# A change to a kernel

A Trainium2 kernel in raw Bass. Each change is traced through the code before it is run; then its result is given, and at the end why.

## The inputs

From the reference program:

~~~python
kernel_name = 'mk_flamingo_gated_d2_seqx_r4_a01b9a'
~~~

The reference program's inputs, by name, type and shape:

~~~text
x: float32 [4, 512, 256]
ctx_1024: float32 [4, 512, 256]
mask_BxS2_bf1: bool [4, 512]
mask_Bx1xSxS2_if1: int32 [4, 1, 512, 512]
g_xattn: float32 [2]
g_ffn: float32 [2]
L0_xattn_Wq: float32 [256, 256]
L0_xattn_bq: float32 [256]
L0_xattn_Wk: float32 [256, 256]
L0_xattn_bk: float32 [256]
L0_xattn_Wv: float32 [256, 256]
L0_xattn_bv: float32 [256]
L0_xattn_Wp: float32 [256, 256]
L0_xattn_bp: float32 [256]
L0_ffn_w1: float32 [1024, 256]
L0_ffn_b1: float32 [1024]
L0_ffn_w2: float32 [256, 1024]
L0_ffn_b2: float32 [256]
L1_xattn_W_q: float32 [256, 256]
L1_xattn_b_q: float32 [256]
L1_xattn_W_k: float32 [256, 256]
L1_xattn_b_k: float32 [256]
L1_xattn_W_v: float32 [256, 256]
L1_xattn_b_v: float32 [256]
L1_xattn_W_o: float32 [256, 256]
L1_xattn_b_o: float32 [256]
L1_ffn_w_router: float32 [8, 256]
L1_ffn_w1_stack: float32 [8, 256, 256]
L1_ffn_w2_stack: float32 [8, 256, 256]
L1_ffn_ws1: float32 [512, 256]
L1_ffn_ws2: float32 [256, 512]
~~~

## The kernel

This version passes the check below. Parts that the changes do not touch are left out, as marked.

~~~python
from contextlib import ExitStack
import numpy as np
# ... lines 3 to 8 stand in the diff
U16 = mybir.dt.uint16
U8 = mybir.dt.uint8
ALU = mybir.AluOpType
ACT = mybir.ActivationFunctionType
AX = mybir.AxisListType
P = 128
B, S, D = 4, 512, 256
HEADS, HD = 16, 16
NT = S // P
KT = D // P
# ... lines 19 to 25 stand in the diff
SCALE = HD ** -0.5
VW = HD + 1
PARTS = 6 * HD
MAX_K = PARTS + 1
ST_K = MAX_K + 3
Q_PART = [0, 1, 2, 0, 1, 0]
K_PART = [0, 0, 0, 1, 1, 2]
ITEMS = 4
FILLS = (6 + 6 + 1, 6 + 6)
CONSTS = 8
LN_LINKS, GATE_LINKS = 21, 20
# ... lines 37 to 47 stand in the diff
            7: [("D", 0), ("H", 1)], 8: [("D", 1)], 9: [("J", 2)], 10: [("J", 3)],
            11: [("H", 2)], 12: [("D", 2), ("H", 3)], 13: [("D", 3)]}
    if rot:
        for at, k in ((5, 0), (6, 1), (10, 2), (11, 3)):
# ... lines 52 to 91 left out
def bass_flamingo(nc, d, out):
    ctx = ExitStack()
    with ctx:
        def sb(name, shape, dt=F32):
            return ctx.enter_context(nc.sbuf_tensor(name, shape, dt))
# ... lines 97 to 152 stand in the diff
        const_in = sem("const_in")
        w_in = sem("w_in")
        const_ok = sem("const_ok")
        gate_ok = sem("gate_ok")
        chain = sem("dve_chain")
        ln_done = sem("ln_done")
        a_filled, a_drained = sem("a_filled"), sem("a_drained")
        b_filled, b_drained = sem("b_filled"), sem("b_drained")
        ctxk_in, ctxv_in = sem("ctxk_in"), sem("ctxv_in")
        hi_done, mid_done = sem("hi_done"), sem("mid_done")
        rest_done, split_done = sem("rest_done"), sem("split_done")
        spill = [sem(f"spill{i}") for i in range(ITEMS)]
        slot_in = [[sem(f"slot_in{i}{h}") for h in range(2)] for i in range(2)]
        maxrow_in = [sem(f"maxrow_in{i}") for i in range(2)]
        maskrow = sem("maskrow")
        mrow_in = sem("mrow_in")
        max_filled, max_drained = sem("max_filled"), sem("max_drained")
        st_filled, exp_done = sem("st_filled"), sem("exp_done")
        pv_done, heads_out = sem("pv_done"), sem("heads_out")
        v_ready = sem("v_ready")
        m_split = sem("m_split")
        key_ok = sem("key_ok")
        x_upd = sem("x_upd")
        mstage_in = sem("mstage_in")
        m_stage_free = sem("m_stage_free")
        rows_in = sem("rows_in")
        out_done = sem("out_done")
        m_ready = sem("m_ready")
# ... lines 181 to 183 left out
        b_order = {e: j + 1 for j, e in enumerate(e for e in plan if e[1] in ("R", "V", "M", "OT", "OP") or e[1:4:2] == ("C", 4))}
        A_END, B_END = [], []
        for l in range(2):
            A_END.append(max(v for e, v in a_order.items() if e[0] == l))
            B_END.append(max(v for e, v in b_order.items() if e[0] == l))
        scratch = nc.dram_tensor("qk_parts", [2 * B * ITEMS, 8, HD, 3, S], BF16, kind="Internal").ap()
# ... lines 190 to 233 stand in the diff
            def load(dst, src, s):
                sp.dma_start(dst, src).then_inc(s, 16)
            def load_weights(l):
                if l:
                    sp.wait_ge(b_drained, B_END[0])
                    sp.wait_ge(x_upd, 2 * B)
# ... lines 240 to 264 left out
            def spill_parts(g, k):
                sp.wait_ge(split_done, ITEMS * g + k + 1)
# ... lines 267 to 306 left out
            for l in range(2):
                if l:
                    load_weights(1)
                    mask_load(0, 0)
                    sp.wait_ge(ff[0]["x_done"], 2 * B)
# ... lines 312 to 329 left out
                        fill_max_rows(g, k)
                    if kind == "V" and k == 1 and n + 1 < B:
                        ctx_v_load(l, n + 1)
# ... lines 333 to 349 stand in the diff
                             x[:, bass.ds(n * NT, NT), :]).then_inc(out_done, 16)
# ... lines 351 to 356 stand in the diff
            pool.tensor_copy(ident_b[:, :], ident[:, :]).then_inc(const_ok, 1)
            def attention(l):
                for _, kind, n, k in plans[l]:
                    g = batch(l, n)
                    item = ITEMS * g + k
                    if kind == "H":
# ... lines 363 to 367 left out
                        pool.tensor_tensor(rest[:, :], src, parts[:, k, 0, :], ALU.subtract).then_inc(rest_done, 1)
                    if kind == "D":
                        pool.wait_ge(mid_done, item + 1)
                        pool.wait_ge(rest_done, item + 1)
# ... lines 372 to 386 stand in the diff
            act.wait_ge(const_in, 16 * CONSTS)
            act.activation(tanhg[:, :], gates[:, :], ACT.Tanh).then_inc(gate_ok, 1)
            def attention(l):
                for e in plans[l]:
                    _, kind, n, k = e
                    g = batch(l, n)
                    if kind == "T":
                        act.wait_ge(a_filled, a_order[e])
                        act.copy(xnT[:, k, :], ps[:, A_BANK, :]).then_inc(a_drained, 1)
                    if kind == "J":
                        act.wait_ge(a_filled, a_order[e])
                        if g:
                            act.wait_ge(split_done, ITEMS * (g - 1) + k + 1)
                        act.activation(f[:, k, :], ps[:, A_BANK, :], ACT.Identity,
                                       bias=bqk[:, l, k:k + 1]).then_inc(a_drained, 1)
                    if kind == "STEP":
                        G = STEPS * g + k
                        for j in range(4):
# ... lines 405 to 408 left out
                            act.activation(probs[:, G % 2, j, :], ps[:, ST_BANK[o % 3], :], ACT.Exp,
                                           scale=SCALE).then_inc(exp_done, 1)
                    if kind == "E":
# ... lines 412 to 415 left out
                        act.copy(o_heads[:, k % 2, :], ps[:, PV_BANK, :]).then_inc(heads_out, 1)
                    if kind == "OF":
                        act.wait_ge(a_filled, a_order[e])
                        if g:
# ... lines 420 to 472 stand in the diff
                if a_order[e] > 1:
                    pe.wait_ge(a_drained, a_order[e] - 1)
                return ps[:, A_BANK, :]
# ... lines 476 to 488 left out
            def scores(l, g, s, j):
# ... lines 490 to 497 left out
                mm = pe.matmul(ps[:, ST_BANK[o % 3], :], k_op[0:ST_K, sl, h, kt * P:(kt + 1) * P],
                               q_op[0:ST_K, sl, h, :], start=True, stop=(l == 0))
                if l:
                    mm = pe.matmul(ps[:, ST_BANK[o % 3], :], ident_b[:, :], m_add_k[:, g % 3, kt, :],
                                   start=False, stop=True)
                mm.then_inc(st_filled, 1)
            def value_product(g, s):
# ... lines 505 to 510 left out
                for j in range(4):
                    mm = pe.matmul(ps[32 * j:32 * j + VW, PV_BANK, :], values[:, g % 2, kt, 4 * (s // 4) + j, :],
                                   probs[:, G % 2, j, :], start=(kt == 0), stop=(kt == 3))
                mm.then_inc(pv_done, 1)
            def attention(l):
                for e in plans[l]:
                    _, kind, n, k = e
                    g = batch(l, n)
                    if kind == "T":
                        bank = bank_a(e)
                        pe.wait_ge(ln_done, g + 1)
                        for t in range(NT):
                            mm = pe.transpose(bank[:, t * P:(t + 1) * P], xn[:, t, k * P:(k + 1) * P], ident[:, :])
                        mm.then_inc(a_filled, 1)
                    if kind == "C" and k == 4:
                        bank = bank_b(e)
                        pe.wait_ge(m_stage_free, 4 * n + 4)
                        for t in range(NT):
                            mm = pe.matmul(bank, ones_b[:, :], m_on[:, t, :], start=(t == 0), stop=(t == NT - 1))
# ... lines 530 to 553 left out
                    if kind == "V":
                        bank = bank_b(e)
                        pe.wait_ge(ctxv_in, 16 * (g + 1))
                        for t in range(2):
                            tok = (2 * k + t) * P
                            for c in range(KT):
                                mm = pe.matmul(bank[:, t * D:(t + 1) * D], ctx_v[:, c, tok:tok + P],
# ... lines 561 to 582 left out
                    if kind == "OT":
                        bank = bank_b(e)
                        pe.wait_ge(heads_out, 4 * g + k + 1)
                        for t in range(NT):
                            mm = pe.transpose(bank[:, t * P:(t + 1) * P], o_heads[:, k % 2, t * P:(t + 1) * P],
                                              ident[:, :])
                        mm.then_inc(b_filled, 1)
                    if kind == "OF":
                        bank = bank_a(e)
                        pe.wait_ge(b_drained, b_order[(l, "OT", n, 3)])
                        for t in range(NT):
                            mm = pe.transpose(bank[:, t * P:(t + 1) * P], o_tok[:, t, k * P:(k + 1) * P], ident[:, :])
                        mm.then_inc(a_filled, 1)
                    if kind == "OP":
                        bank = bank_b(e)
                        pe.wait_ge(a_drained, a_order[(l, "OF", n, 1)])
                        for t in range(2):
                            tok = (2 * k + t) * P
                            for c in range(KT):
                                mm = pe.matmul(bank[:, t * D:(t + 1) * D], o_feat[:, c, tok:tok + P],
                                               w_att[:, 3, c, :], start=(c == 0), stop=(c == KT - 1))
                        mm.then_inc(b_filled, 1)
# ... lines 605 to 610 left out
            def tokens(s, n):
                pe.wait_ge(s["ln"], n * 1 + 1)
                for k in range(KT):
                    pe.wait_ge(s["t_drained"], 1 + n * KT + k)
                    for t in range(NT):
                        mm = pe.transpose(ps[:, T_BANK, t * P:(t + 1) * P], xn[:, t, k * P:(k + 1) * P], ident[:, :])
                    mm.then_inc(s["t_filled"], 1)
            def up0(n):
                s = ff[0]
                pe.wait_ge(s["t_drained"], 1 + n * KT + KT)
# ... lines 621 to 639 stand in the diff
            pe.wait_ge(const_ok, 3)
# ... lines 641 to 652 stand in the diff
                tokens(s, n + 1)
                down0(n)
            up0(B - 1)
            down0(B - 1)
            pe.wait_ge(s["u_drained"], 1 + HT * B)
            pe.wait_ge(s["d_drained"], 1 + 2 * B)
            pe.wait_ge(s["t_drained"], 1 + KT * B)
            attention(1)
            leave_attention(1)
            s = ff[1]
            def route(n):
                pe.wait_ge(s["t_drained"], 1 + n * KT + KT)
# ... lines 665 to 694 stand in the diff
                for e in range(1, UNITS):
                    up1(n, e)
                    down1(n, e - 1)
                if not last:
                    tokens(s, n + 1)
                    route(n + 1)
                down1(n, UNITS - 1)
# ... lines 702 to 705 left out
        def _(dve):
            links = [0]
            def link(ins):
                links[0] += 1
                ins.then_inc(chain, 1)
                dve.wait_ge(chain, links[0])
            def stand():
                dve.sem_inc(stood, 1)
            def layer_norm(rows, count):
                for t in range(NT):
                    last = dve.bn_stats(stats[:, t, :], rows[:, t, :])
                count(last)
                stand()
                for t in range(NT):
                    last = dve.bn_aggr(mv[:, t, :], stats[:, t, :])
# ... lines 721 to 731 left out
                for t in range(NT):
                    last = dve.tensor_scalar(xn[:, t, :], rows[:, t, :], mv[:, t, 0:1], nw[:, 1, t:t + 1],
                                             ALU.subtract, ALU.mult)
                return last
            def attention(l):
                for e in plans[l]:
# ... lines 738 to 825 left out
                    if kind == "OP":
# ... lines 827 to 831 left out
                        for t in range(2):
                            r = n * NT + 2 * k + t
                            gt = tok_gate[:, r:r + 1] if l == 0 else tanhg[:, 1:2]
                            last = dve.scalar_tensor_tensor(x[:, r, :], upd[:, t, :], gt, x[:, r, :], ALU.mult, ALU.add)
# ... lines 836 to 843 left out
            def mask_piece(e, n, k):
# ... lines 845 to 851 left out
                if k == 1:
# ... lines 853 to 855 left out
                    for t in range(NT):
                        last = dve.tensor_scalar(m_add_q[:, n % 2, t, :], m_on[:, t, :], -1.0, row_any[:, 1, t:t + 1],
                                                 ALU.add, ALU.mult)
                    link(last)
                if k == 4:
                    dve.wait_ge(b_filled, b_order[e])
                    dve.tensor_scalar(any_bc, ps[:, B_BANK, :], 1.0, None, ALU.min).then_inc(b_drained, 1)
                    dve.wait_ge(b_drained, b_order[e])
                    link(dve.tensor_scalar(any_big, any_bc, BIG, None, ALU.mult))
                    for t in range(NT):
                        last = dve.scalar_tensor_tensor(m_add_k[:, (B + n) % 3, t, :], m_on[:, t, :], -1.0, any_big,
                                                        ALU.add, ALU.mult)
                    last.then_inc(m_ready, 1)
# ... lines 869 to 872 left out
            def row_max(l, q, qt):
# ... lines 874 to 881 left out
                if l == 0:
                    dve.tensor_reduce(to, bank, AX.X, ALU.max).then_inc(max_drained, 1)
                else:
                    dve.wait_ge(max_drained, o)
                    dve.tensor_tensor_reduce(junk, bank, m_add_q[:, (g - B) % 2, qt, :], 1.0, LOWEST,
                                             ALU.add, ALU.max, to).then_inc(max_drained, 1)
# ... lines 888 to 891 left out
            link(dve.tensor_copy(key_on[:, :], km8[:, :]))
            dve.wait_ge(gate_ok, 1)
            link(dve.tensor_scalar(tok_gate[:, :], key_on[:, :], tanhg[:, 0:1], None, ALU.mult))
            attention(0)
            def ff_norm(s, l, n, count):
# ... lines 897 to 911 stand in the diff
                    made[0] += 1
                    ins.then_inc(sem_, 1)
                    dve.wait_ge(sem_, n * per + made[0])
                return count
            def output0(n, count):
                for half in range(2):
                    dve.wait_ge(s["d_filled"], 1 + n * 2 + half + 1)
                    dve.tensor_tensor(upd[:, :, :], ps[:, D_BANK[half], :].rearrange("p (t n) -> p t n", t=2),
                                      alpha2[:, :].unsqueeze(1).to_broadcast([P, 2, D]), ALU.mult).then_inc(s["d_drained"], 1)
                    dve.wait_ge(s["d_drained"], 1 + n * 2 + half + 1)
                    count(dve.tensor_tensor(upd[:, :, :], upd[:, :, :], b2_bc[:, :].unsqueeze(1).to_broadcast([P, 2, D]),
                                            ALU.add))
                    rows = x[:, bass.ds(n * NT + 2 * half, 2), :]
                    dve.scalar_tensor_tensor(rows, upd[:, :, :], tanhg[:, 2:3], rows, ALU.mult,
                                             ALU.add).then_inc(s["x_done"], 1)
                    dve.wait_ge(s["x_done"], n * 2 + half + 1)
            PER0 = LN_LINKS + 2
# ... lines 929 to 934 stand in the diff
            s = ff[1]
            def gating(n, count):
                dve.wait_ge(s["r_filled"], n * 1 + 1)
                count(dve.tensor_copy(logit[:, :, :], ps[:, R_BANK, 0:NT * EXPERTS].rearrange("p (t n) -> p t n", t=NT)))
                stand()
                for t in range(NT):
                    last = dve.max(top[:, t, :], logit[:, t, :])
                count(last)
                stand()
                for t in range(NT):
                    last = dve.max_index(top_i[:, t, :], top[:, t, :], logit[:, t, :])
                count(last)
                count(dve.tensor_copy(top_f[:, :, :], top_i[:, :, 0:2]))
                dve.tensor_tensor(g_w[:, :, 0:1], top[:, :, 1:2], top[:, :, 0:1], ALU.subtract).then_inc(s["g_diff"], 1)
                dve.wait_ge(s["g_exp"], n * 1 + 1)
                count(dve.tensor_scalar(g_w[:, :, 2:3], g_w[:, :, 1:2], 1.0, None, ALU.add))
                count(dve.reciprocal(g_w[:, :, 2:3], g_w[:, :, 2:3]))
                count(dve.tensor_scalar(g_w[:, :, 2:3], g_w[:, :, 2:3], tanhg[:, 3:4], None, ALU.mult))
                count(dve.tensor_tensor(g_w[:, :, 3:4], g_w[:, :, 1:2], g_w[:, :, 2:3], ALU.mult))
# ... lines 954 to 961 stand in the diff
                for half in range(2):
                    u = 2 * e + half
                    dve.wait_ge(s["d_filled"], 1 + n * 2 * UNITS + u + 1)
                    dve.wait_ge(s["d_drained"], 1 + n * 2 * UNITS + u)
                    for t in range(2):
                        rows = x[:, bass.ds(n * NT + 2 * half + t, 1), :]
# ... lines 968 to 986 stand in the diff
    angle = np.concatenate([angle, angle], axis=1)
    rot = np.zeros((P, P), np.float32)
    for m in range(P):
        low = m % HD < HD // 2
        rot[m + HD // 2 if low else m - HD // 2, m] = -1.0 if low else 1.0
    return {
        "ident": np.eye(P, dtype=np.float32), "rot": rot,
        "cosT": np.tile(np.cos(angle).T, (P // HD, 1)).astype(np.float32),
        "sinT": np.tile(np.sin(angle).T, (P // HD, 1)).astype(np.float32),
# ... lines 996 to 1001 stand in the diff
           L1_xattn_W_q, L1_xattn_b_q, L1_xattn_W_k, L1_xattn_b_k, L1_xattn_W_v, L1_xattn_b_v, L1_xattn_W_o, L1_xattn_b_o,
           L1_ffn_w_router, L1_ffn_w1_stack, L1_ffn_w2_stack, L1_ffn_ws1, L1_ffn_ws2):
    import concourse.bacc as bacc
    from concourse.bass_utils import run_bass_kernel_spmd
    A = np.asarray
    key_mask = A(mask_BxS2_bf1).view(np.uint8)
    pair_mask = A(mask_Bx1xSxS2_if1)[:, 0]
    arrays = {
# ... lines 1010 to 1012 left out
        "l0_wq": A(L0_xattn_Wq).T, "l0_wk": A(L0_xattn_Wk).T, "l0_wv": A(L0_xattn_Wv).T, "l0_wo": A(L0_xattn_Wp).T,
        "l0_bqk": np.concatenate([A(L0_xattn_bk).reshape(KT, P), A(L0_xattn_bq).reshape(KT, P)]).T,
        "l0_bv": A(L0_xattn_bv), "l0_bo": A(L0_xattn_bp),
        "l1_wq": A(L1_xattn_W_q), "l1_wk": A(L1_xattn_W_k), "l1_wv": A(L1_xattn_W_v), "l1_wo": A(L1_xattn_W_o),
# ... lines 1017 to 1024 stand in the diff
    nc = bacc.Bacc("TRN2", target_bir_lowering=False, num_devices=1)
    d = {name: nc.dram_tensor(f"in_{name}", a.shape, mybir.dt.from_np(a.dtype), kind="ExternalInput").ap()
         for name, a in arrays.items()}
    out = nc.dram_tensor("out", [B, S, D], F32, kind="ExternalOutput").ap()
# ... lines 1029 to 1031 left out
~~~

## The check

Each version is built for the chip and then run in the instruction-level simulator with its race detector on. The run must end, and the outputs must be finite and agree with the reference within bounds. A version can fail by a data race, a semaphore race, a deadlock, NaN or inf, wrong values, a read of memory that it has not written, or a refusal by the build. The simulator fills memory that was never written with NaN and refuses most reads of bytes that still belong to an earlier tile.

## Change 1, to the kernel above

~~~diff
--- before.py
+++ after.py
@@ -3,6 +3,7 @@
 import concourse.bass as bass
 from concourse import mybir
 F32 = mybir.dt.float32
+F32R = mybir.dt.float32r
 BF16 = mybir.dt.bfloat16
 I32 = mybir.dt.int32
 U32 = mybir.dt.uint32
@@ -19,7 +20,9 @@
 HID = 1024
 HT = HID // P
 EXPERTS, EF, SF = 8, 256, 512
-UNITS = EXPERTS + 1
+SHARED = SF // EF
+UNITS = SHARED + EXPERTS
+UT = EF // P
 EPS = 1e-5
 BIG = 1e30
 LOWEST = -3e38
@@ -37,11 +40,6 @@
 LAG = 6
 EARLY = 10
 STEPS = 16
-def unit_tiles(e):
-    return (SF if e == 0 else EF) // P
-def unit_start(e):
-    return sum(unit_tiles(j) for j in range(e))
-TILES = unit_start(UNITS)
 def plan_layer(masked):
     rot = not masked
     prep = {2: [("LN", 0)], 3: [("T", 0), ("T", 1)], 4: [("J", 0)], 5: [("J", 1)], 6: [("H", 0)],
@@ -97,56 +95,99 @@
         def sem(name):
             return ctx.enter_context(nc.semaphore(name))
         x = sb("x_tok", [P, B * NT, D])
+        xn = sb("xn", [P, NT, D])
+        v_tmp = sb("v_tmp", [P, 2, D])
+        upd = v_tmp
+        junk = v_tmp[:, 0, :].bitcast(BF16)
+        ident = sb("ident", [P, P])
+        ident_b = sb("ident_b", [P, P], BF16)
+        ones_b = sb("ones_b", [P, P], BF16)
+        ones_f = sb("ones_f", [P, HEADS])
+        gates = sb("gates", [P, 4])
+        tanhg = sb("tanhg", [P, 4])
+        km8 = sb("km8", [P, B * NT], U8)
+        key_on = sb("key_on", [P, B * NT])
+        tok_gate = sb("tok_gate", [P, B * NT])
+        stats = sb("stats", [P, NT, 6])
+        mv = sb("mv", [P, NT, 2])
+        nw = sb("nw", [P, 4, NT])
+        alpha1 = sb("alpha1", [P, HT])
+        b1_col = sb("b1_col", [P, HT])
+        w_rt = sb("w_rt", [P, KT, EXPERTS])
+        logit = sb("logit", [P, NT, EXPERTS])
+        top = sb("top", [P, NT, 8])
+        top_i = sb("top_i", [P, NT, 8], U32)
+        top_f = sb("top_f", [P, NT, 2])
+        g_w = sb("g_w", [P, NT, 4])
+        hot = sb("hot", [P, 2, EXPERTS])
+        gate = sb("gate", [P, NT, UNITS])
+        iota_e = sb("iota_e", [P, EXPERTS])
+        with ExitStack() as stack:
+            def over(name, shape, dt=F32):
+                return stack.enter_context(nc.sbuf_tensor(name, shape, dt))
+            xT_hi = over("xT_hi", [P, KT, S], F32R)
+            xT_lo = over("xT_lo", [P, KT, S], F32R)
+            w1_s = over("w1_sign", [P, KT, HID], F32R)
+            w2_s = over("w2_sign", [P, HT, D], F32R)
+            w1_f = over("w1_float", [P, KT, HID])
+            w1_n = over("w1_natural", [P, HT, D])
+            w2_f = over("w2_float", [P, HT, D])
+            alpha2 = over("alpha2", [P, D])
+            b2_bc = over("b2_bc", [P, D])
+        with ExitStack() as stack:
+            def over(name, shape, dt=F32):
+                return stack.enter_context(nc.sbuf_tensor(name, shape, dt))
+            we_f = over("we_float", [P, UNITS, 2, UT * D])
+            xT = over("xT", [P, KT, S])
+            xT_hi1 = over("xT_hi1", [P, KT, S], F32R)
+            xT_lo1 = over("xT_lo1", [P, KT, S], F32R)
+            raw1 = over("raw1", [P, 4, S])
         big = sb("operands", [P, 2 * 2 * HEADS * S], BF16)
         q_op = big[:, 0:2 * HEADS * S].rearrange("p (s h n) -> p s h n", s=2, h=HEADS)
         k_op = big[:, 2 * HEADS * S:].rearrange("p (s h n) -> p s h n", s=2, h=HEADS)
-        probs = sb("probs", [P, 2, 4, S])
-        parts = sb("parts", [P, ITEMS, 3, S], BF16)
-        ctx_k = sb("ctx_k", [P, KT, S])
-        ctx_v = sb("ctx_v", [P, KT, S])
-        xn = sb("xn", [P, NT, D])
-        xnT = sb("xnT", [P, KT, S])
-        f = sb("f", [P, ITEMS, S])
-        rotated = sb("rotated", [P, S])
-        rest = sb("rest", [P, S])
-        values = sb("values", [P, 2, NT, HEADS, VW])
-        v_tmp = sb("v_tmp", [P, 2, D])
-        o_tok = sb("o_tok", [P, NT, D])
-        o_heads = sb("o_heads", [P, 2, S])
-        o_feat = sb("o_feat", [P, KT, S])
+        with ExitStack() as stack:
+            def over(name, shape, dt=F32):
+                return stack.enter_context(nc.sbuf_tensor(name, shape, dt))
+            we = over("we_parts", [P, UNITS, 2, 2, UT * D], F32R)
+            hid1 = over("hid1", [P, 2, 2, UT, S], F32R)
         w_att = sb("w_att", [P, 4, KT, D])
         bqk = sb("bqk", [P, 2, ITEMS])
         bv_bc = sb("bv_bc", [P, D])
         bo_bc = sb("bo_bc", [P, D])
         tables = sb("tables", [P, 2, S])
         cos_t, sin_t = tables[:, 0, :], tables[:, 1, :]
+        any_bc, any_big = tables[:, 0, :], tables[:, 1, :]
         rot_m = sb("rot_m", [P, P])
-        ident = sb("ident", [P, P])
-        ident_b = sb("ident_b", [P, P], BF16)
-        ones_b = sb("ones_b", [P, P], BF16)
-        gates = sb("gates", [P, 4])
-        tanhg = sb("tanhg", [P, 4])
-        km8 = sb("km8", [P, B * NT], U8)
-        key_on = sb("key_on", [P, B * NT])
-        tok_gate = sb("tok_gate", [P, B * NT])
+        parts = sb("parts", [P, ITEMS, 3, S], BF16)
+        ctx_k = sb("ctx_k", [P, KT, S])
+        ctx_v = sb("ctx_v", [P, KT, S])
+        xnT = sb("xnT", [P, KT, S])
+        f = sb("f", [P, ITEMS, S])
+        rotated = sb("rotated", [P, S])
+        rest = sb("rest", [P, S])
         mrow8 = sb("mrow8", [1, S], U8)
         mask_row = sb("mask_row", [1, S], BF16)
-        stats = sb("stats", [P, NT, 6])
-        mv = sb("mv", [P, NT, 2])
-        nw = sb("nw", [P, 4, NT])
+        m_stage = sb("m_stage", [P, 2, S], I32)
+        rot_tmp = m_stage[:, 0, :].bitcast(F32)
+        m_on = sb("m_on", [P, NT, S], BF16)
+        m_add_q = sb("m_add_q", [P, 2, NT, S], BF16)
+        row_any = sb("row_any", [P, 2, NT])
+        with ExitStack() as stack:
+            def over(name, shape, dt=F32):
+                return stack.enter_context(nc.sbuf_tensor(name, shape, dt))
+            raw0 = over("raw0", [P, 4, S])
+            hid0_hi = over("hid0_hi", [P, HT, S], F32R)
+            hid0_lo = over("hid0_lo", [P, HT, S], F32R)
+        probs = sb("probs", [P, 2, 4, S])
+        values = sb("values", [P, 2, NT, HEADS, VW])
+        m_add_k = sb("m_add_k", [P, 3, NT, S], BF16)
+        o_tok = sb("o_tok", [P, NT, D])
+        o_heads = sb("o_heads", [P, 2, S])
+        o_feat = sb("o_feat", [P, KT, S])
         max_q = sb("max_q", [P, HEADS * NT])
         m_rest = sb("m_rest", [4 * NT, 2, P])
         m_parts = sb("m_parts", [4 * NT, 2, 3, P], BF16)
         rec = sb("rec", [P, NT, 4])
-        upd = v_tmp
-        m_stage = sb("m_stage", [P, 2, S], I32)
-        rot_tmp = m_stage[:, 0, :].bitcast(F32)
-        m_on = sb("m_on", [P, NT, S], BF16)
-        m_add_q = sb("m_add_q", [P, 2, NT, S], BF16)
-        m_add_k = sb("m_add_k", [P, 3, NT, S], BF16)
-        row_any = sb("row_any", [P, 2, NT])
-        any_bc, any_big = tables[:, 0, :], tables[:, 1, :]
-        junk = v_tmp[:, 0, :].bitcast(BF16)
         ps = ctx.enter_context(nc.psum_tensor("ps", [P, 8, S], F32))
         ST_BANK, MAX_BANK, PV_BANK, A_BANK, B_BANK = (0, 1, 2), (3, 4), 5, 6, 7
         x_in = [sem(f"x_in{n}") for n in range(B)]
@@ -190,44 +231,28 @@
         def batch(l, n):
             return l * B + n
         ff = [dict((k, sem(f"ff{l}_{k}")) for k in (
-            "ln", "t_filled", "t_drained", "u_filled", "u_drained", "h_ready", "d_filled", "d_drained",
-            "w_in", "w_ok", "r_filled", "g_diff", "g_exp", "gate", "x_done")) for l in range(2)]
-        FROM_ONE = {"pe": ("t_filled", "d_filled"), "act": ("t_drained", "u_drained"), "dve": ("d_drained", "gate")}
+            "ln",
+            "t_filled",
+            "t_hi", "t_drained",
+            "u_filled",
+            "u_drained",
+            "squared",
+            "h_hi", "h_lo",
+            "d_filled",
+            "d_drained",
+            "w_in", "w_hi", "w_lo", "r_filled", "g_diff", "g_exp", "gate", "x_done")) for l in range(2)]
+        FROM_ONE = {"pe": [(0, "t_filled"), (0, "d_filled"), (1, "t_filled"), (1, "d_filled")],
+                    "act": [(0, "u_drained"), (1, "u_drained")],
+                    "dve": [(0, "t_drained"), (0, "d_drained"), (1, "t_drained"), (1, "d_drained"), (1, "gate")],
+                    "pool": [(0, "h_lo"), (1, "h_lo")]}
         def count_from_one(eng, who):
-            for l in range(2):
-                for k in FROM_ONE[who]:
-                    eng.sem_inc(ff[l][k], 1)
+            for l, k in FROM_ONE[who]:
+                eng.sem_inc(ff[l][k], 1)
         alpha_ok = sem("alpha_ok")
         w2_sums = sem("w2_sums")
         stood = sem("stood")
         chain0, chain1 = sem("dve_chain_ff0"), sem("dve_chain_ff1")
         U_BANK, D_BANK, T_BANK, R_BANK = (0, 1, 2, 3), (4, 5), 6, 7
-        fview = big[:, :].bitcast(F32)
-        hid = fview[:, 0:HT * S].rearrange("p (t n) -> p t n", t=HT)
-        hid_e = fview[:, 0:2 * 4 * S].rearrange("p (b t n) -> p b t n", b=2, t=4)
-        w1_s = fview[:, 4096:4096 + KT * HID].rearrange("p (k n) -> p k n", k=KT)
-        w2_s = fview[:, 6144:6144 + HT * D].rearrange("p (k n) -> p k n", k=HT)
-        w1_n = fview[:, 8192:8192 + HT * D].rearrange("p (k n) -> p k n", k=HT)
-        w1_abs = fview[:, 10240:10240 + HT * D].rearrange("p (k n) -> p k n", k=HT)
-        w2_abs = fview[:, 12288:12288 + HT * D].rearrange("p (k n) -> p k n", k=HT)
-        we1 = fview[:, 4096:4096 + EXPERTS * KT * EF].rearrange("p (e k n) -> p e k n", e=EXPERTS, k=KT)
-        we2 = fview[:, 8192:8192 + EXPERTS * KT * D].rearrange("p (e k n) -> p e k n", e=EXPERTS, k=KT)
-        ws1 = fview[:, 12288:12288 + KT * SF].rearrange("p (k n) -> p k n", k=KT)
-        ws2 = fview[:, 13312:13312 + 4 * D].rearrange("p (k n) -> p k n", k=4)
-        alpha1 = sb("alpha1", [P, HT])
-        b1_col = sb("b1_col", [P, HT])
-        alpha2 = fview[:, 14336:14336 + D]
-        b2_bc = fview[:, 14336 + D:14336 + 2 * D]
-        w_rt = sb("w_rt", [P, KT, EXPERTS])
-        logit = sb("logit", [P, NT, EXPERTS])
-        top = sb("top", [P, NT, 8])
-        top_i = sb("top_i", [P, NT, 8], U32)
-        top_f = sb("top_f", [P, NT, 2])
-        g_w = sb("g_w", [P, NT, 4])
-        hot = sb("hot", [P, 2, EXPERTS])
-        gate = sb("gate", [P, NT, UNITS])
-        iota_e = sb("iota_e", [P, EXPERTS])
-        ones_f = sb("ones_f", [P, HEADS])
         block = ctx.enter_context(nc.Block())
         @block.sync
         def _(sp):
@@ -333,17 +358,15 @@
                 sp.wait_ge(st_filled, 64 * B * (l + 1))
                 w = ff[l]["w_in"]
                 if l == 0:
-                    load(w1_s, d["w1T"].rearrange("(k p) n -> p k n", p=P), w)
-                    load(w1_n, d["w1"].rearrange("(k p) n -> p k n", p=P), w)
-                    load(w2_s, d["w2T"].rearrange("(k p) n -> p k n", p=P), w)
+                    load(w1_f[:, :, :], d["w1T"].rearrange("(k p) n -> p k n", p=P), w)
+                    load(w1_n[:, :, :], d["w1"].rearrange("(k p) n -> p k n", p=P), w)
+                    load(w2_f[:, :, :], d["w2T"].rearrange("(k p) n -> p k n", p=P), w)
                     load(b1_col[:, :], d["b1"], w)
                     load(b2_bc[:, :], d["b2"].partition_broadcast(P), w)
                 else:
                     load(w_rt[:, :, :], d["w_router"].rearrange("(k p) n -> p k n", p=P), w)
-                    load(ws1, d["ws1T"].rearrange("(k p) n -> p k n", p=P), w)
-                    load(ws2, d["ws2T"].rearrange("(k p) n -> p k n", p=P), w)
-                    load(we1, d["we1T"].rearrange("e (k p) n -> p (e k) n", p=P), w)
-                    load(we2, d["we2T"].rearrange("e (k p) n -> p (e k) n", p=P), w)
+                    for e in range(0, UNITS, 2):
+                        load(we_f[:, e:e + 2, :, :], d["units"][e:e + 2].rearrange("e j p c -> p (e j) c"), w)
             with sp.Fori(0, B) as n:
                 sp.wait_ge(ff[1]["d_drained"], 1 + n * 2 * UNITS + 2 * UNITS)
                 sp.dma_start(out[bass.ds(n, 1), :, :].rearrange("a (t p) n -> p (a t) n", p=P),
@@ -351,6 +374,7 @@
             sp.wait_ge(out_done, 16 * B)
         @block.gpsimd
         def _(pool):
+            count_from_one(pool, "pool")
             pool.memset(ones_b[:, :], 1.0).then_inc(const_ok, 1)
             pool.memset(ones_f[:, :], 1.0).then_inc(const_ok, 1)
             pool.wait_ge(const_in, 16 * CONSTS)
@@ -372,15 +396,35 @@
                         pool.tensor_tensor(parts[:, k, 2, :], rest[:, :], parts[:, k, 1, :],
                                            ALU.subtract).then_inc(split_done, 1)
             attention(0)
+            s0 = ff[0]
+            def hidden_rest(n):
+                for t in range(HT):
+                    pool.wait_ge(s0["h_hi"], n * HT + t + 1)
+                    pool.tensor_tensor(hid0_lo[:, t, :], raw0[:, t % 4, :], hid0_hi[:, t, :].bitcast(F32),
+                                       ALU.subtract).then_inc(s0["h_lo"], 1)
+            with pool.Fori(0, B) as n:
+                hidden_rest(n)
             attention(1)
-            s = ff[1]
-            with pool.Fori(0, B) as n:
+            s1 = ff[1]
+            def weight_rest(e):
+                pool.wait_ge(s1["w_hi"], e + 1)
+                pool.tensor_tensor(we[:, e, 1, :, :], we_f[:, e, :, :], we[:, e, 0, :, :].bitcast(F32),
+                                   ALU.subtract).then_inc(s1["w_lo"], 1)
+            def unit_rest(n, e):
+                for t in range(UT):
+                    o = UT * e + t
+                    pool.wait_ge(s1["h_hi"], n * UNITS * UT + o + 1)
+                    pool.tensor_tensor(hid1[:, 1, e % 2, t, :], raw1[:, o % 4, :], hid1[:, 0, e % 2, t, :].bitcast(F32),
+                                       ALU.subtract).then_inc(s1["h_lo"], 1)
+            weight_rest(0)
+            weight_rest(1)
+            for e in range(UNITS):
+                unit_rest(0, e)
+                if e + 2 < UNITS:
+                    weight_rest(e + 2)
+            with pool.Fori(1, B) as n:
                 for e in range(UNITS):
-                    for t in range(unit_tiles(e)):
-                        o = unit_start(e) + t
-                        pool.wait_ge(s["u_drained"], 1 + n * TILES + o + 1)
-                        h = hid_e[:, e % 2, t, :]
-                        pool.tensor_tensor(h, h, h, ALU.mult).then_inc(s["h_ready"], 1)
+                    unit_rest(n, e)
         @block.scalar
         def _(act):
             count_from_one(act, "act")
@@ -420,53 +464,71 @@
                             pl, pn = divmod(g - 1, B)
                             act.wait_ge(b_filled, b_order[(pl, "OP", pn, 1)])
                         act.copy(o_feat[:, k, :], ps[:, A_BANK, :]).then_inc(a_drained, 1)
-            def transposed(s, n):
+            def transposed(s, n, high):
                 for k in range(KT):
                     act.wait_ge(s["t_filled"], 1 + n * KT + k + 1)
-                    act.copy(xnT[:, k, :], ps[:, T_BANK, :]).then_inc(s["t_drained"], 1)
+                    act.copy(high[:, k, :], ps[:, T_BANK, :]).then_inc(s["t_hi"], 1)
             def gelu(n):
                 s = ff[0]
                 for t in range(HT):
                     act.wait_ge(s["u_filled"], n * HT + t + 1)
+                    act.wait_ge(s["h_lo"], 1 + n * HT + max(0, t - 3))
+                    act.activation(raw0[:, t % 4, :], ps[:, U_BANK[t % 4], :], ACT.Gelu, bias=b1_col[:, t:t + 1],
+                                   scale=alpha1[:, t:t + 1]).then_inc(s["u_drained"], 1)
+                    act.wait_ge(s["u_drained"], 1 + n * HT + t + 1)
                     if t == 0:
                         act.wait_ge(s["d_filled"], 1 + n * 2)
-                    act.activation(hid[:, t, :], ps[:, U_BANK[t % 4], :], ACT.Gelu, bias=b1_col[:, t:t + 1],
-                                   scale=alpha1[:, t:t + 1]).then_inc(s["u_drained"], 1)
+                    act.copy(hid0_hi[:, t, :], raw0[:, t % 4, :]).then_inc(s["h_hi"], 1)
             attention(0)
             s = ff[0]
             act.wait_ge(s["w_in"], 16 * 5)
-            act.activation(w2_abs, w2_s, ACT.Abs).then_inc(s["w_ok"], 1)
-            act.activation(w1_s, w1_s, ACT.Sign).then_inc(s["w_ok"], 1)
-            act.wait_ge(s["w_ok"], 1)
-            act.activation(w2_s, w2_s, ACT.Sign).then_inc(s["w_ok"], 1)
+            act.activation(w1_s[:, :, :], w1_f[:, :, :], ACT.Sign).then_inc(s["w_hi"], 1)
+            act.activation(w2_s[:, :, :], w2_f[:, :, :], ACT.Sign).then_inc(s["w_hi"], 1)
+            act.wait_ge(s["w_hi"], 2)
+            act.activation(w2_f[:, :, :], w2_f[:, :, :], ACT.Abs).then_inc(s["w_hi"], 1)
             act.wait_ge(alpha_ok, 1)
-            transposed(s, 0)
+            transposed(s, 0, xT_hi)
             with act.Fori(0, B - 1) as n:
                 gelu(n)
-                transposed(s, n + 1)
+                transposed(s, n + 1, xT_hi)
             gelu(B - 1)
             attention(1)
             s = ff[1]
-            transposed(s, 0)
+            act.wait_ge(x_upd, 4 * B)
+            for e in range(UNITS):
+                if e % 2 == 0:
+                    act.wait_ge(s["w_in"], 16 * (e // 2 + 2))
+                act.copy(we[:, e, 0, :, :], we_f[:, e, :, :]).then_inc(s["w_hi"], 1)
+                if e == 3:
+                    transposed(s, 0, xT_hi1)
             def rectify(n, e):
-                for t in range(unit_tiles(e)):
-                    o = unit_start(e) + t
-                    act.wait_ge(s["u_filled"], n * TILES + o + 1)
+                for t in range(UT):
+                    o = UT * e + t
+                    act.wait_ge(s["u_filled"], n * UNITS * UT + o + 1)
+                    act.wait_ge(s["h_lo"], 1 + n * UNITS * UT + max(0, o - 3))
+                    act.activation(raw1[:, o % 4, :], ps[:, U_BANK[o % 4], :], ACT.Relu).then_inc(s["u_drained"], 1)
+            def high_parts(n, e):
+                for t in range(UT):
+                    o = UT * e + t
+                    act.wait_ge(s["squared"], n * UNITS * UT + o + 1)
                     if t == 0:
                         act.wait_ge(s["d_filled"], 1 + n * 2 * UNITS + max(0, 2 * (e - 1)))
-                    act.activation(hid_e[:, e % 2, t, :], ps[:, U_BANK[o % 4], :],
-                                   ACT.Relu).then_inc(s["u_drained"], 1)
+                    act.copy(hid1[:, 0, e % 2, t, :], raw1[:, o % 4, :]).then_inc(s["h_hi"], 1)
             def second_weight(n):
                 act.wait_ge(s["g_diff"], n * 1 + 1)
                 act.activation(g_w[:, :, 1:2], g_w[:, :, 0:1], ACT.Exp).then_inc(s["g_exp"], 1)
-            second_weight(0)
+            def experts(n, last):
+                rectify(n, 0)
+                second_weight(n)
+                for e in range(UNITS):
+                    if e + 1 < UNITS:
+                        rectify(n, e + 1)
+                    high_parts(n, e)
+                if not last:
+                    transposed(s, n + 1, xT_hi1)
             with act.Fori(0, B - 1) as n:
-                for e in range(UNITS):
-                    rectify(n, e)
-                transposed(s, n + 1)
-                second_weight(n + 1)
-            for e in range(UNITS):
-                rectify(B - 1, e)
+                experts(n, False)
+            experts(B - 1, True)
         @block.tensor
         def _(pe):
             def bank_a(e):
@@ -621,19 +683,24 @@
                 for t in range(HT):
                     pe.wait_ge(s["u_drained"], 1 + n * HT + max(0, t - 3))
                     for c in range(KT):
-                        mm = pe.matmul(ps[:, U_BANK[t % 4], :], w1_s[:, c, t * P:(t + 1) * P], xnT[:, c, :],
-                                       start=(c == 0), stop=(c == KT - 1))
+                        for tokens_part in (xT_hi, xT_lo):
+                            mm = pe.matmul(ps[:, U_BANK[t % 4], :], w1_s[:, c, t * P:(t + 1) * P], tokens_part[:, c, :],
+                                           start=(c == 0 and tokens_part is xT_hi),
+                                           stop=(c == KT - 1 and tokens_part is xT_lo))
                     mm.then_inc(s["u_filled"], 1)
             def down0(n):
                 s = ff[0]
-                pe.wait_ge(s["u_drained"], 1 + n * HT + HT)
                 for half in range(2):
                     pe.wait_ge(s["d_drained"], 1 + n * 2)
                     for t in range(2):
                         tok = (2 * half + t) * P
                         for c in range(HT):
-                            mm = pe.matmul(ps[:, D_BANK[half], t * D:(t + 1) * D], hid[:, c, tok:tok + P],
-                                           w2_s[:, c, :], start=(c == 0), stop=(c == HT - 1))
+                            if half == 0 and t == 0:
+                                pe.wait_ge(s["h_lo"], 1 + n * HT + c + 1)
+                            for part in (hid0_hi, hid0_lo):
+                                mm = pe.matmul(ps[:, D_BANK[half], t * D:(t + 1) * D], part[:, c, tok:tok + P],
+                                               w2_s[:, c, :], start=(c == 0 and part is hid0_hi),
+                                               stop=(c == HT - 1 and part is hid0_lo))
                     mm.then_inc(s["d_filled"], 1)
             count_from_one(pe, "pe")
             pe.wait_ge(const_in, 16 * CONSTS)
@@ -641,12 +708,11 @@
             attention(0)
             leave_attention(0)
             s = ff[0]
-            pe.wait_ge(s["w_ok"], 1)
+            pe.wait_ge(s["w_hi"], 3)
             for c in range(HT):
-                mm = pe.matmul(ps[:, D_BANK[0], 0:D], ones_f[:, 0:1].to_broadcast([P, P]), w2_abs[:, c, :], start=(c == 0), stop=(c == HT - 1))
+                mm = pe.matmul(ps[:, D_BANK[0], 0:D], ones_f[:, 0:1].to_broadcast([P, P]), w2_f[:, c, :], start=(c == 0), stop=(c == HT - 1))
             mm.then_inc(w2_sums, 1)
             tokens(s, 0)
-            pe.wait_ge(s["w_ok"], 3)
             pe.wait_ge(alpha_ok, 2)
             with pe.Fori(0, B - 1) as n:
                 up0(n)
@@ -665,30 +731,35 @@
                 pe.wait_ge(s["gate"], 1 + n * 1)
                 for t in range(NT):
                     for c in range(KT):
-                        mm = pe.matmul(ps[:, R_BANK, t * EXPERTS:(t + 1) * EXPERTS], xnT[:, c, t * P:(t + 1) * P],
+                        mm = pe.matmul(ps[:, R_BANK, t * EXPERTS:(t + 1) * EXPERTS], xT[:, c, t * P:(t + 1) * P],
                                        w_rt[:, c, :], start=(c == 0), stop=(c == KT - 1))
                 mm.then_inc(s["r_filled"], 1)
+            HI_LO = ((0, 0), (0, 1), (1, 0))
             def up1(n, e):
-                for t in range(unit_tiles(e)):
-                    o = unit_start(e) + t
-                    pe.wait_ge(s["u_drained"], 1 + n * TILES + max(0, o - 3))
+                pe.wait_ge(s["w_lo"], e + 1)
+                for t in range(UT):
+                    o = UT * e + t
+                    pe.wait_ge(s["u_drained"], 1 + n * UNITS * UT + max(0, o - 3))
                     for c in range(KT):
-                        w = ws1[:, c, t * P:(t + 1) * P] if e == 0 else we1[:, e - 1, c, t * P:(t + 1) * P]
-                        mm = pe.matmul(ps[:, U_BANK[o % 4], :], w, xnT[:, c, :], start=(c == 0), stop=(c == KT - 1))
+                        for j, (a, b) in enumerate(HI_LO):
+                            w = we[:, e, a, 0, c * EF + t * P:c * EF + (t + 1) * P]
+                            mm = pe.matmul(ps[:, U_BANK[o % 4], :], w, (xT_hi1, xT_lo1)[b][:, c, :],
+                                           start=(c == 0 and j == 0), stop=(c == KT - 1 and j == 2))
                     mm.then_inc(s["u_filled"], 1)
             def down1(n, e):
-                pe.wait_ge(s["h_ready"], n * TILES + unit_start(e) + unit_tiles(e))
+                pe.wait_ge(s["h_lo"], 1 + n * UNITS * UT + UT * (e + 1))
                 for half in range(2):
                     pe.wait_ge(s["d_drained"], 1 + n * 2 * UNITS + max(0, 2 * e + half - 1))
                     for t in range(2):
-                        tok, last = (2 * half + t) * P, unit_tiles(e) - 1
-                        for c in range(unit_tiles(e)):
-                            w = ws2[:, c, :] if e == 0 else we2[:, e - 1, c, :]
-                            mm = pe.matmul(ps[:, D_BANK[half], t * D:(t + 1) * D], hid_e[:, e % 2, c, tok:tok + P],
-                                           w, start=(c == 0), stop=(c == last))
+                        tok = (2 * half + t) * P
+                        for c in range(UT):
+                            for j, (a, b) in enumerate(HI_LO):
+                                mm = pe.matmul(ps[:, D_BANK[half], t * D:(t + 1) * D], hid1[:, b, e % 2, c, tok:tok + P],
+                                               we[:, e, a, 1, c * D:(c + 1) * D],
+                                               start=(c == 0 and j == 0), stop=(c == UT - 1 and j == 2))
                     mm.then_inc(s["d_filled"], 1)
             tokens(s, 0)
-            pe.wait_ge(s["w_in"], 16 * 5)
+            pe.wait_ge(s["w_in"], 16)
             route(0)
             def experts(n, last):
                 up1(n, 0)
@@ -897,15 +968,23 @@
                 dve.wait_ge(x_upd, n * 2 + 2 + 2 * B * l)
                 dve.wait_ge(s["t_filled"], 1 + n * KT)
                 layer_norm(x[:, bass.ds(n * NT, NT), :], count).then_inc(s["ln"], 1)
+            def token_rest(s, n, high, low, whole):
+                for k in range(KT):
+                    dve.wait_ge(s["t_hi"], n * KT + k + 1)
+                    if whole is not None:
+                        dve.tensor_copy(whole[:, k, :], ps[:, T_BANK, :])
+                    dve.tensor_tensor(low[:, k, :], ps[:, T_BANK, :], high[:, k, :].bitcast(F32),
+                                      ALU.subtract).then_inc(s["t_drained"], 1)
             s = ff[0]
             dve.wait_ge(a_filled, A_END[0])
             ff_norm(s, 0, 0, link)
             dve.wait_ge(s["w_in"], 16 * 5)
-            link(dve.tensor_reduce(alpha1[:, :], w1_n, AX.X, ALU.add, apply_absolute_value=True))
+            link(dve.tensor_reduce(alpha1[:, :], w1_n[:, :, :], AX.X, ALU.add, apply_absolute_value=True))
             dve.tensor_scalar(alpha1[:, :], alpha1[:, :], 1.0 / D, None, ALU.mult).then_inc(alpha_ok, 1)
             dve.wait_ge(w2_sums, 1)
             dve.tensor_scalar(alpha2[:, :], ps[:, D_BANK[0], 0:D], 1.0 / HID, None, ALU.mult).then_inc(alpha_ok, 1)
             dve.wait_ge(alpha_ok, 2)
+            token_rest(s, 0, xT_hi, xT_lo, None)
             def looped(sem_, per, n, start):
                 made = [start]
                 def count(ins):
@@ -929,6 +1008,7 @@
             with dve.Fori(0, B - 1) as n:
                 c = looped(chain0, PER0, n, 0)
                 ff_norm(s, 0, n + 1, c)
+                token_rest(s, n + 1, xT_hi, xT_lo, None)
                 output0(n, c)
             output0(B - 1, looped(chain0, PER0, B - 1, 0))
             attention(1)
@@ -954,8 +1034,8 @@
                 for t in range(NT):
                     count(dve.tensor_scalar(hot[:, 0, :], iota_e[:, :], top_f[:, t, 0:1], g_w[:, t, 2:3], ALU.is_equal, ALU.mult))
                     count(dve.tensor_scalar(hot[:, 1, :], iota_e[:, :], top_f[:, t, 1:2], g_w[:, t, 3:4], ALU.is_equal, ALU.mult))
-                    count(dve.tensor_tensor(gate[:, t, 1:UNITS], hot[:, 0, :], hot[:, 1, :], ALU.add))
-                    last = dve.tensor_scalar(gate[:, t, 0:1], ones_f[:, 0:1], tanhg[:, 3:4], None, ALU.mult)
+                    count(dve.tensor_tensor(gate[:, t, SHARED:UNITS], hot[:, 0, :], hot[:, 1, :], ALU.add))
+                    last = dve.tensor_scalar(gate[:, t, 0:SHARED], ones_f[:, 0:SHARED], tanhg[:, 3:4], None, ALU.mult)
                 last.then_inc(s["gate"], 1)
                 dve.wait_ge(s["gate"], 1 + n * 1 + 1)
             def output1(n, e):
@@ -968,19 +1048,31 @@
                         last = dve.scalar_tensor_tensor(rows, ps[:, D_BANK[half], t * D:(t + 1) * D].unsqueeze(1),
                                                         gate[:, 2 * half + t, e:e + 1], rows, ALU.mult, ALU.add)
                     last.then_inc(s["d_drained"], 1)
+            def squares(n, e):
+                for t in range(UT):
+                    o = UT * e + t
+                    dve.wait_ge(s["u_drained"], 1 + n * UNITS * UT + o + 1)
+                    h = raw1[:, o % 4, :]
+                    dve.tensor_tensor(h, h, h, ALU.mult).then_inc(s["squared"], 1)
             PER1 = LN_LINKS + GATE_LINKS
+            def experts(n, last):
+                c = looped(chain1, PER1, n, 0)
+                squares(n, 0)
+                gating(n, c)
+                for e in range(UNITS):
+                    if e + 1 < UNITS:
+                        squares(n, e + 1)
+                    output1(n, e)
+                    if e == 2 and not last:
+                        ff_norm(s, 1, n + 1, c)
+                if not last:
+                    token_rest(s, n + 1, xT_hi1, xT_lo1, xT)
             dve.wait_ge(a_filled, A_END[1])
             ff_norm(s, 1, 0, link)
-            gating(0, link)
+            token_rest(s, 0, xT_hi1, xT_lo1, xT)
             with dve.Fori(0, B - 1) as n:
-                c = looped(chain1, PER1, n, 0)
-                for e in range(UNITS):
-                    output1(n, e)
-                    if e == 2:
-                        ff_norm(s, 1, n + 1, c)
-                gating(n + 1, c)
-            for e in range(UNITS):
-                output1(B - 1, e)
+                experts(n, False)
+            experts(B - 1, True)
 def tables_of_shape():
     inv = (1.0 / np.float32(10000.0) ** (np.arange(0, HD, 2, dtype=np.float32) / np.float32(HD))).astype(np.float32)
     angle = np.outer(np.arange(S, dtype=np.float32), inv).astype(np.float32)
@@ -996,6 +1088,11 @@
         "iota": np.arange(EXPERTS, dtype=np.float32),
         "ones_row": np.full((4, 2 * HEADS * S), 0x3F80, np.uint16)
     }
+def expert_units(ws1, ws2, w1, w2):
+    up = np.concatenate([ws1.reshape(SHARED, EF, D), w1]).transpose(0, 2, 1)
+    down = np.concatenate([ws2.reshape(D, SHARED, EF).transpose(1, 2, 0), w2.transpose(0, 2, 1)])
+    tiles = np.stack([up.reshape(UNITS, KT, P, EF), down.reshape(UNITS, UT, P, D)], axis=1)
+    return tiles.transpose(0, 1, 3, 2, 4).reshape(UNITS, 2, P, UT * D)
 def kernel(x, ctx_1024, mask_BxS2_bf1, mask_Bx1xSxS2_if1, g_xattn, g_ffn,
            L0_xattn_Wq, L0_xattn_bq, L0_xattn_Wk, L0_xattn_bk, L0_xattn_Wv, L0_xattn_bv, L0_xattn_Wp, L0_xattn_bp,
            L0_ffn_w1, L0_ffn_b1, L0_ffn_w2, L0_ffn_b2,
@@ -1017,8 +1114,8 @@
         "l1_bqk": np.concatenate([A(L1_xattn_b_k).reshape(KT, P), A(L1_xattn_b_q).reshape(KT, P)]).T,
         "l1_bv": A(L1_xattn_b_v), "l1_bo": A(L1_xattn_b_o),
         "w1": A(L0_ffn_w1), "w1T": A(L0_ffn_w1).T, "b1": A(L0_ffn_b1).reshape(HT, P).T, "w2T": A(L0_ffn_w2).T, "b2": A(L0_ffn_b2),
-        "w_router": A(L1_ffn_w_router).T, "we1T": A(L1_ffn_w1_stack).transpose(0, 2, 1),
-        "we2T": A(L1_ffn_w2_stack).transpose(0, 2, 1), "ws1T": A(L1_ffn_ws1).T, "ws2T": A(L1_ffn_ws2).T,
+        "w_router": A(L1_ffn_w_router).T,
+        "units": expert_units(A(L1_ffn_ws1), A(L1_ffn_ws2), A(L1_ffn_w1_stack), A(L1_ffn_w2_stack)),
         **tables_of_shape(),
     }
     arrays = {name: np.ascontiguousarray(a) for name, a in arrays.items()}
~~~

### Trace

**Step 1. Hunks in order.**
- F32R is added. UNITS becomes SHARED + EXPERTS = 2 + 8 = 10, UT = 2. The unit_tiles helpers go.
- SBUF is laid out again. Three `over` groups are allocated and released, so the tensors after them lie on the same bytes. Two groups lie under `big`, one under `w_att` and on, one under `probs` and on.
- Semaphores: t_hi, squared, h_hi, h_lo, w_hi and w_lo are new. t_drained moves from ACT to DVE; Pool owns h_lo. `fview` is removed.
- Sync: `units` comes in five pair loads, after w_rt, all on ff1 w_in.
- Pool: hidden_rest, weight_rest and unit_rest.
- ACT: high parts, raw0/raw1, weight copies.
- PE: hi/lo products; w_in wait lowered to 16.
- DVE: token_rest, squares, a new `experts`, gate widths.
- Host: expert_units builds `units`.

**Step 2. Space.** Prefix up to `iota_e`: x_tok 16384, xn 4096, v_tmp 2048, identities and ones 1088, small tensors 1232 (1280 if padded to 32). That is at most 24896. `big` is 65536, giving 90432. From w_att to row_any: 69696. probs 16384, values 8704, m_add_k 12288, three o_ tensors 12288: 49664. max_q, m_rest, m_parts, rec: 2880. Sum 212672, against about 212,800. Only gate grew, 144 to 160. It fits by about 150 bytes. The groups end lower: 51200 and 61440 inside `big`'s 65536; we plus hid1 at 90432 + 98304 = 188736; raw0 and hid0 at 90432 + 110656 = 201088.

**Step 3. Does layer 0's overlay destroy anything still needed?** Group 1 lies in bytes 0 to 51200 of `big`, and the removed views reached 59392, so it covers no byte of `big` that they did not. Its loads follow `sp.wait_ge(st_filled, 64 * B * (l + 1))`; ACT and DVE wait `w_in` 80 before writing there. Group 4 covers probs, values and most of m_add_k. m_stage and w_att lie below it, so their early layer 1 loads are clear. Whether the ones column of `values` is rewritten per batch lies in left-out DVE lines; that stays unsettled.

**Step 4. Layer 0 flow.** ACT raises w_hi to 1 and 2 with the signs, waits 2, then does Abs in place on w2_f. PE's wait of 3 covers all. tokens(0), k=0 needs t_drained 1, DVE's initial count. k=1 needs 2, from token_rest k=0, which needs t_hi 1 and comes after alpha_ok 2 on DVE. w2_sums precedes tokens on PE, so this runs. gelu t=4 overwrites raw0 slot 0 after h_lo ≥ 2, so Pool has read tile 0. hid0_hi at t=0 waits d_filled 1+2n. In the loop PE runs up0(n), tokens(n+1), down0(n). DVE runs `token_rest(s, n + 1, ...)` before `output0(n, c)`, so tokens' k=1 is released without down0(n). For n=0 the cycle is absent, and n=1 and 2 repeat it shifted.

**Step 5. T_BANK.** ACT reads it, then increments t_hi; DVE waits t_hi before reading; PE refills after t_drained from DVE. The three accesses are chained, and no engine pair meets in that bank. In token_rest DVE has one PSUM operand, and Pool's operands are all SBUF. Both operands of each new split matmul are F32R, and the w2_f and router products keep F32 on both sides.

**Step 6. Do partial w_in counts name a particular load?** Sync issues w_rt and five unit loads without a wait between them. PE waits 16, and ACT waits `16 * (e // 2 + 2)` = 32, 48, 64, 80, 96. The Trainium skill's DMA page says that DMAs in flight on one semaphore can fill each other's count, and that completion per issuing engine is not FIFO. So 32 can be met by parts of later loads while units 0 and 1 are incomplete. Only 96 is a total. This is a possible semaphore race, and what it does depends on completion order.

**Step 7. Layer 1 start.** ACT waits x_upd 4B and copies units 0 to 3, then transposes. DVE's token_rest(0) gives t_drained 3. PE route(0) needs 3 and gate 1. up1(0,0) needs w_lo 1; Pool supplies it. rectify(0,0) precedes second_weight(0), and DVE has squares(0,0) then gating(0). g_diff and g_exp are exchanged without a cycle. For a middle unit, e=4: DVE does squares(5), then output1(4); PE has issued up1(5) then down1(4). That runs.

**Step 8. The end of batch 0 in layer 1.** Does moving t_drained to DVE agree with PE's order? PE's tail is:
`tokens(s, n + 1)`, `route(n + 1)`, then `down1(n, UNITS - 1)`.
At that point d_filled is 1 + 18 = 19, from units 0 to 8. tokens(1), k=0 needs ln 2, given by ff_norm at e == 2, and t_drained 1+2+0 = 3, already there. It fills the bank, and t_filled becomes 4. k=1 needs `t_drained` ≥ 1+2+1 = 4.

**Step 9. Who supplies the fourth count?** Only DVE's token_rest(1), k=0. In DVE's `experts` it stands after the loop over all units. The loop's last trip is output1(0, 9), half 0, with
`dve.wait_ge(s["d_filled"], 1 + n * 2 * UNITS + u + 1)`
and u = 18: d_filled ≥ 20. That count comes from down1(0, 9), which PE has not reached. ACT can finish high_parts(0,9), since that needs d_filled 1+16 = 17, and transposed(1) k=0 raises t_hi to 3; it cannot raise t_drained. PE waits on DVE and DVE waits on PE, and no other engine increments either semaphore. The old code let ACT drain T_BANK, free of output1.

**Step 10. Remaining places.** The gate slice SHARED:UNITS is 8 wide and matches `hot`; gate 0:2 takes two ones times one scalar. expert_units stacks up as (10,2,128,256) and down as (10,2,128,256), then gives (10,2,128,512), matching `we_f`. up1's slice c*EF + t*P agrees with that. hid1's slot e%2 is guarded by d_filled 1+2(e-1), which marks the completion of down1(e-2). The data maths looks right.

**Step 11. Weighing.** Two faults stand. The partial w_in waits come earlier in time, but whether they bite depends on DMA completion order and on how the detector treats loads on one queue. The cycle of steps 8 and 9 holds on every schedule in the first trip of layer 1. The forecast is a hang, with a semaphore race on w_in as the nearest alternative.

Verdict before the run: it deadlocks (chance of passing: 3 in 100).

### Result

The version failed with a semaphore race.

~~~text
SemaphoreRace: Activation (I-2628) waits for semaphore $177 ff1_w_in >= 32, which can be met by SP (I-615) (incremented it to 16), SP (I-616) (incremented it to 32) and also by SP (I-619) (incremented it to 80), SP (I-620) (incremented it to 96): on hardware the wait may pass after either.
~~~

## Trying a fix

Step 6 found it: Activation's `ff1_w_in >= 32` can be met by SP's I-619 and I-620, units loads, instead of I-615 and I-616. Only 96 is safe; PE's 16 has the same slip. Steps 8 and 9's cycle is mended too: `token_rest` must precede `output1(n, UNITS - 1)`.

~~~diff
--- before.py
+++ after.py
@@ -496,7 +496,6 @@
             s = ff[1]
             act.wait_ge(x_upd, 4 * B)
+            act.wait_ge(s["w_in"], 16 * (UNITS // 2 + 1))
             for e in range(UNITS):
-                if e % 2 == 0:
-                    act.wait_ge(s["w_in"], 16 * (e // 2 + 2))
                 act.copy(we[:, e, 0, :, :], we_f[:, e, :, :]).then_inc(s["w_hi"], 1)
                 if e == 3:
@@ -760,5 +759,5 @@
                     mm.then_inc(s["d_filled"], 1)
             tokens(s, 0)
-            pe.wait_ge(s["w_in"], 16)
+            pe.wait_ge(s["w_in"], 16 * (UNITS // 2 + 1))
             route(0)
             def experts(n, last):
@@ -1063,9 +1062,9 @@
                     if e + 1 < UNITS:
                         squares(n, e + 1)
+                    elif not last:
+                        token_rest(s, n + 1, xT_hi1, xT_lo1, xT)
                     output1(n, e)
                     if e == 2 and not last:
                         ff_norm(s, 1, n + 1, c)
-                if not last:
-                    token_rest(s, n + 1, xT_hi1, xT_lo1, xT)
             dve.wait_ge(a_filled, A_END[1])
             ff_norm(s, 1, 0, link)
~~~

Six loads give exactly 96, so neither `w_in` wait can pass early. After `output1(n, 8)`, DVE now drains the token bank; ACT's `t_hi` needs only units already squared, so PE reaches `down1(n, 9)`. The old token parts are free, since `up1(n, 9)` precedes `tokens`. No space or counter total changes. The main risk is a race or stale value under the new overlays, such as the ones column of `values`, which the first message hid. Chance of passing: 77 in 100.

The patched version passed the check.

The pass confirms that waits for all six loads clear the race and that the program ends. No run tested the moved `token_rest` alone, and the patched version was not run on a chip. It adds more order than needed: ACT's first weight copy and PE's `route(0)` now wait for every pair load. The forecast says that `t_hi` "needs only units already squared"; `high_parts(n, 9)` also waits for `d_filled`, which `down1(n, 7)` supplies.

## Why change 1 failed

The Trainium skill's DMA page gives the rule: a DMA's engines finish independently, so DMAs in flight on one semaphore can fill each other's count. Before the change PE waited `16 * 5`, the total of its five loads.

A chip would be harmed: ACT could split `we_f` bytes that have not landed, and that page records stale reads from this pattern.

The trace in hindsight. Step 6 found the race, and step 11 ranked it wrongly: it made the race depend on "how the detector treats loads on one queue". Step 6 had already cited that completion on one issuing engine is not FIFO, so nothing was open. The ACT wait of 32 stands before `transposed(s, 0, xT_hi1)` and before the batch loop, whereas the cycle of steps 8 and 9 needs the end of batch 0. The race is met first.

The cycle itself recounts correctly: PE needs `t_drained` 4, DVE needs `d_filled` 20. No run met it, since the race came first and the patched version puts `token_rest` before the last `output1`.

Step 1 was false in saying "Three `over` groups": the diff opens four, and the step itself then places four. Step 3 was false in saying that group 4 covers "most of m_add_k". The group is 40960 bytes, and probs, values and m_add_k take 37376, so it covers all of m_add_k and 3584 bytes of o_tok. Step 3 also left group 3 untested; `act.wait_ge(x_upd, 4 * B)` stands before ACT's writes there.

To carry over. Where several DMAs raise one semaphore, treat a wait for a partial count as a semaphore race, even where one engine issues all the loads, unless each DMA that the wait does not count is ordered after the wait or after the increments that it counts. Rank it by where the first such wait stands in the program.
